# A change to a kernel

A Trainium2 kernel in raw Bass. Each change is traced through the code before it is run; then its result is given, and at the end why.

## The inputs

From the reference program:

~~~python
kernel_name = 'mk_gnn_ffn_d1_gnn_r16_01e7d6'
~~~

The reference program's inputs, by name, type and shape:

~~~text
x: float32 [625, 512]
src: int32 [10625]
dst: int32 [10625]
L0_gnn_eps: float32 []
L0_gnn_W1: float32 [512, 1024]
L0_gnn_b1: float32 [1024]
L0_gnn_g1: float32 [1024]
L0_gnn_be1: float32 [1024]
L0_gnn_W2: float32 [1024, 512]
L0_gnn_b2: float32 [512]
L0_gnn_g2: float32 [512]
L0_gnn_be2: float32 [512]
L0_ffn_Wr: float32 [512, 64]
L0_ffn_sWg: float32 [2, 512, 512]
L0_ffn_sWu: float32 [2, 512, 512]
L0_ffn_sWd: float32 [2, 512, 512]
L0_ffn_Wg: float32 [64, 512, 512]
L0_ffn_Wu: float32 [64, 512, 512]
L0_ffn_Wd: float32 [64, 512, 512]
~~~

## The kernel

This version passes the check below. Parts that the changes do not touch are left out, as marked.

~~~python
import concourse.bass as bass
from concourse import mybir
from contextlib import ExitStack
f32 = mybir.dt.float32
f32r = mybir.dt.float32r
bf16 = mybir.dt.bfloat16
i16 = mybir.dt.int16
i32 = mybir.dt.int32
u32 = mybir.dt.uint32
ALU = mybir.AluOpType
ACT = mybir.ActivationFunctionType
AX = mybir.AxisListType
def gnn_moe_kernel(nc, x_in, src_in, dst_in, eps_in, W1, b1, g1, be1, W2, b2, g2, be2,
                   Wr, sWg, sWu, sWd, Wg, Wu, Wd, out):
    N, D = x_in.shape
    NE = src_in.shape[0]
    H = W1.shape[1]
    E = Wg.shape[0]
    NS = sWg.shape[0]
    TOPK = 6
    EPS = 1e-5
    P = 125
    T = N // P
    C = NE // P
    assert N == T * P and NE == C * P and D == 512 and H == 2 * D and E == 64
    KD = D // 128
    KH = H // 128
    U = 11
    CP = -(-C // U) * U
    HALF = 314
    NP = 2 * HALF
    CAP = 88
    TILES = -(-N // CAP)
    ROWS = TILES * CAP
    DUMMY = N
    TAB = DUMMY + CAP
    MAXOV = 128
    NR = 9
    NSH = NS * T
    ITEM0 = 4 + 3 * NS
    ITEMS = ITEM0 + 3 * E
    ctx = ExitStack()
    with ctx:
        base = [-(-nc.sbuf_base // 64) * 64]
        def region(size):
            at = base[0]
            base[0] = at + -(-size // 64) * 64
            assert base[0] <= nc.sbuf_usable_end, base[0]
            return at
        class Region:
            def __init__(self, size):
                self.start, self.end = region(size), 0
                self.end = base[0]
                self.at = self.start
            def rewind(self):
                self.at = self.start
            def place(self, name, shape, dt):
                n = mybir.dt.size(dt)
                for s in shape[1:]:
                    n *= s
                t = nc.alloc_sbuf_tensor_at(name, shape, dt, offset=self.at)
                self.at += -(-n // 32) * 32
                assert self.at <= self.end, (name, self.at - self.end)
                return t
        rMisc = Region(11136)
        rX = Region(T * D * 4)
        rH0 = Region(T * D * 4)
        rAT = Region(T * N * 4)
        rHT = Region(2 * KD * NP * 4 + 64)
# ... lines 70 to 79 left out
        before = m("before", [P, P], bf16)
# ... lines 81 to 92 left out
        after = m("after", [C, 1], f32)
# ... lines 94 to 105 left out
        vtmp = m("vtmp", [128, T], f32)
        marks = m("marks", [1, T + 2], f32)
        bscale = m("bscale", [128, KH + KD], f32)
        bshift = m("bshift", [128, KH + KD], f32)
        ovrow = m("ovrow", [1, 2 * MAXOV + 1], i32)
        lidx = m("lidx", [CAP, 1], i32)
        gidx = [m(f"gidx{i}", [CAP, 1], i32) for i in range(2)]
        sidx = [m(f"sidx{i}", [CAP, 1], i32) for i in range(2)]
        wr_f = m("wr_f", [128, KD, E], f32)
        wr_hi = m("wr_hi", [128, KD, E], f32r)
        wr_lo = m("wr_lo", [128, KD, E], f32r)
        x_sb = rX.place("x_sb", [P, T, D], f32)
        h0 = rH0.place("h0", [P, T, D], f32)
        rH0.rewind()
# ... lines 120 to 147 left out
        ysb = [rWin.place(f"ysb{i}", [CAP, D], f32) for i in range(2)]
# ... lines 149 to 179 left out
        ocol = rOh.place("ocol", [128, 6], f32)
        idx_sb = rOh.place("idx_sb", [CAP, E], i32)
        gate_sb = rOh.place("gate_sb", [CAP, E], f32)
        lcol = rOh.place("lcol", [CAP, 2], f32)
        iota64 = rOh.place("iota64", [128, E], f32)
        rowoff = rOh.place("rowoff", [128, E], f32)
        rHT.rewind()
        src_i = rHT.place("src_i", [C, P], i32)
        dstf = rHT.place("dstf", [C, P], f32)
        srcf = rHT.place("srcf", [C, P], f32)
        zrows = rHT.place("zrows", [CAP, D], f32)
        dst_i = rHT.place("dst_i", [C, P], i32)
        ps = ctx.enter_context(nc.psum_tensor("ps", [128, 8, 512], f32))
        x_tab = nc.dram_tensor("x_tab", [TAB, D], f32, kind="Internal").ap()
        out_tab = nc.dram_tensor("out_tab", [TAB, D], f32, kind="Internal").ap()
        slots = nc.dram_tensor("slots", [E * ROWS, 2], f32, kind="Internal").ap()
        def sem(name):
            return ctx.enter_context(nc.semaphore(name))
        s_edges, s_x, s_vec, s_eps, s_wr = (sem(n) for n in
                                            ("edges_in", "x_in", "vectors_in", "eps_in", "router_in"))
        s_raw = [sem(f"raw_in{i}") for i in range(NR)]
        s_pre = sem("prefilled")
# ... lines 202 to 219 left out
        s_acc = sem("base_sum")
        s_hi, s_lo = sem("weights_hi"), sem("weights_lo")
        s_g, s_u, s_th, s_d, s_tx = (sem(n) for n in ("gate_product", "up_product", "h_T", "down_product", "x_T"))
        s_silu, s_mul, s_hhi, s_hlo, s_y = (sem(n) for n in ("silu_done", "h_done", "h_hi", "h_lo", "y_ready"))
        s_xg = [sem(f"x_gathered{i}") for i in range(2)]
        s_xhi, s_xlo = sem("x_hi"), sem("x_lo")
        s_col = sem("index_column")
        s_go = sem("indirect_let_through")
        s_tab, s_scat, s_lc, s_li, s_out = (sem(n) for n in (
            "out_tab_base", "y_added", "extra_slots_in", "extra_index", "out_done"))
        W1v = W1.rearrange("(k p) n -> p k n", p=128)
        W2v = W2.rearrange("(k p) n -> p k n", p=128)
        first = [W1v[:, :, 0:512], W1v[:, :, 512:1024], W2v[:, 0:KD, :], W2v[:, KD:KH, :]]
        for s in range(NS):
            first += [w[s].rearrange("(k p) n -> p k n", p=128) for w in (sWg, sWu, sWd)]
        experts = [w.rearrange("e (k p) n -> e p k n", p=128) for w in (Wg, Wu, Wd)]
        G_, U_, D_ = 1, 2, 0
        PAIRS = (E - 2) // 2
        SIX = 6
        ROUNDS = (E - 4) // SIX
        assert 3 * SIX % NR == 0 and SIX % 2 == 0 and ROUNDS * SIX == E - 4
        uses = [len([i for i in range(ITEMS) if i % NR == s]) for s in range(NR)]
        def item_of(r, j):
            return ITEM0 + 3 * j - 1 + r
        def slot_of(r, j):
            return item_of(r, j) % NR
        def count_of(r, j, i=None):
            first_round = 16 * (item_of(r, j) // NR + 1)
            return first_round if i is None else i * (16 * 3 * SIX // NR) + first_round
        block = ctx.enter_context(nc.Block())
        @block.sync
        def _(sp):
            sp.dma_start(dst_i[:], dst_in.rearrange("(c p) -> c p", p=P)).then_inc(s_edges, 16)
            sp.dma_start(src_i[:], src_in.rearrange("(c p) -> c p", p=P)).then_inc(s_edges, 16)
            sp.dma_start(x_sb[:], x_in.rearrange("(t p) d -> p t d", p=P)).then_inc(s_x, 16)
            for i in range(2):
                sp.dma_start(raw[i][:], first[i]).then_inc(s_raw[i], 16)
            sp.wait_ge(s_adj, T)
            for i in range(2, ITEM0):
                if i >= NR:
                    sp.wait_ge(s_lo, i - NR + 1)
                if i == 6:
                    sp.wait_ge(s_z, KH + KD)
                if i == 7:
                    sp.wait_ge(s_acc, 1)
                    sp.wait_ge(s_xtab, 16)
                if i == 8:
                    sp.wait_ge(s_dest, 1)
                sp.dma_start(raw[i % NR][:], first[i]).then_inc(s_raw[i % NR], 16)
            for r, i in ((0, ITEM0), (1, ITEM0 + 1)):
                sp.wait_ge(s_lo, i - NR + 1)
                sp.dma_start(raw[i % NR][:], experts[r][0]).then_inc(s_raw[i % NR], 16)
            def load_step(j, c):
                for r in range(3):
                    slot = slot_of(r, c)
                    sp.wait_ge(s_lo, item_of(r, j) - NR + 1)
                    sp.dma_start(raw[slot][:], experts[r][j if r < 2 else j - 1]).then_inc(s_raw[slot], 16)
            for j in range(1, 4):
                load_step(j, j)
            with sp.Fori(0, ROUNDS) as i:
                for c in range(4, 4 + SIX):
                    load_step(i * SIX + c, c)
            sp.wait_ge(s_lo, ITEMS - NR)
            sp.dma_start(raw[(ITEMS - 1) % NR][:], experts[2][E - 1]).then_inc(s_raw[(ITEMS - 1) % NR], 16)
            sp.wait_ge(s_ov, 1)
            total = sp.value_load(ovrow[0:1, 2 * MAXOV:2 * MAXOV + 1], min_val=0, max_val=MAXOV)
            with sp.If(total > 0):
                with sp.Fori(0, total) as o:
                    e = sp.value_load(ovrow[0:1, bass.ds(o, 1)], min_val=0, max_val=E - 1)
                    sp.wait_ge(s_lo, o * 3 + ITEMS)
                    for r in range(3):
                        sp.dma_start(raw[r][:], experts[r][e]).then_inc(s_raw[r], 16)
            sp.wait_ge(s_scat, total * 16 + 16 * E)
            sp.dma_start(out.rearrange("(a b) d -> a (b d)", b=5), out_tab[0:N, :].rearrange("(a b) d -> a (b d)", b=5)).then_inc(s_out, 16)
            sp.wait_ge(s_out, 16)
        @block.gpsimd
        def _(pool):
            g = nc.gpsimd
            g.iota(iota16[:], pattern=[[1, N]], base=0, channel_multiplier=0).then_inc(s_cst, 1)
            g.memset(ident[:], 0.0).then_inc(s_cst, 1)
            pool.wait_ge(s_cst, 2)
# ... lines 301 to 309 left out
            g.iota(lpre[:, :, 0], pattern=[[0, TILES], [1, CAP]], base=DUMMY, channel_multiplier=0,
                   **imp).then_inc(s_cst, 1)
            g.memset(zrows[:], 0.0).then_inc(s_cst, 1)
            pool.wait_ge(s_cst, 10)
            g.dma_start(slots.rearrange("(e r) v -> e (r v)", r=ROWS),
                        lpre[:].rearrange("e r v -> e (r v)")).then_inc(s_pre, 16)
            g.dma_start(x_tab[DUMMY:TAB, :], zrows[:]).then_inc(s_pre, 16)
            g.dma_start(out_tab[DUMMY:TAB, :], zrows[:]).then_inc(s_pre, 16)
            g.memset(before[:], 1.0).then_inc(s_cst, 1)
            pool.wait_ge(s_cst, 11)
            g.affine_select(out=before[:], in_=before[:], compare_op=ALU.is_gt, fill=0.0, base=0,
                            pattern=[[1, P]], channel_multiplier=-1).then_inc(s_cst, 1)
            g.memset(ones_b[:], 1.0).then_inc(s_cst, 1)
            pool.wait_ge(s_xn, T)
            g.dma_start(x_tab[0:N, :].rearrange("(t p) d -> p t d", p=P), xn[:]).then_inc(s_xtab, 16)
            pool.wait_ge(s_z, KH + KD)
            g.iota(iota64[:], pattern=[[1, E]], base=0, channel_multiplier=0, **imp).then_inc(s_cst, 1)
            g.iota(rowoff[:], pattern=[[ROWS, E]], base=0, channel_multiplier=0, **imp).then_inc(s_cst, 1)
            g.iota(pair[:, :, 0].rearrange("p (k t) -> p k t", t=T), pattern=[[0, TOPK], [P, T]], base=0,
                   channel_multiplier=1, **imp).then_inc(s_cst, 1)
            pool.wait_ge(s_dest, 1)
            pool.wait_ge(s_cst, 16)
            pool.wait_ge(s_pre, 48)
            for n in range(TOPK * T):
                g.indirect_dma_start(out=slots, out_offset=bass.IndirectOffsetOnAxis(ap=dest_i[:, n:n + 1].bitcast(u32), axis=0),
                                     in_=pair[:, n, :], in_offset=None).then_inc(s_sct, 16)
            pool.wait_ge(s_sct, 16 * TOPK * T)
            g.dma_start(ltile[:], slots.rearrange("(e r) v -> e r v", r=ROWS)[:, 0:CAP, :]).then_inc(s_lst, 16)
            pool.wait_ge(s_xtab, 16)
            pool.wait_ge(s_idx, 1)
            def gather(j, h, copies):
                g.tensor_copy(gidx[h][:], idx_sb[:, bass.ds(j, 1)]).then_inc(s_col, 1)
                pool.wait_ge(s_col, copies)
                pool.sem_inc(s_go, 1)
                g.indirect_dma_start(out=xg[h][:], out_offset=None, in_=x_tab,
                                     in_offset=bass.IndirectOffsetOnAxis(ap=gidx[h][:].bitcast(u32), axis=0)
                                     ).then_inc(s_xg[h], 16)
            def scatter(j, h, copies):
                g.tensor_copy(sidx[h][:], idx_sb[:, bass.ds(j, 1)]).then_inc(s_col, 1)
                pool.wait_ge(s_col, copies)
                pool.wait_ge(s_y, j + (NSH + 1))
                if not isinstance(j, int) or j >= 1:
                    pool.wait_ge(s_scat, j * 16)
                pool.sem_inc(s_go, 1)
                g.indirect_dma_start(out=out_tab, out_offset=bass.IndirectOffsetOnAxis(ap=sidx[h][:].bitcast(u32), axis=0),
                                     in_=ysb[h][:], in_offset=None, compute_op=ALU.add).then_inc(s_scat, 16)
            gather(0, 0, 1)
            gather(1, 1, 2)
            pool.wait_ge(s_y, NSH)
            g.dma_start(out_tab[0:N, :].rearrange("(t p) d -> p t d", p=P), x_sb[:]).then_inc(s_tab, 16)
            pool.wait_ge(s_tab, 16)
            pool.wait_ge(s_tx, 1)
            gather(2, 0, 3)
            pool.wait_ge(s_tx, 2)
            gather(3, 1, 4)
            pool.wait_ge(s_tx, 3)
            gather(4, 0, 5)
            scatter(0, 0, 6)
            with pool.Fori(0, (E - 6) // 2) as i:
                for h in range(2):
                    pool.wait_ge(s_tx, i * 2 + (h + 4))
                    gather(i * 2 + (5 + h), 1 - h, i * 4 + (7 + 2 * h))
                    scatter(i * 2 + (1 + h), 1 - h, i * 4 + (8 + 2 * h))
            pool.wait_ge(s_tx, E - 2)
            gather(E - 1, 1, 2 * E - 5)
            for j in range(E - 5, E):
                scatter(j, j % 2, E + j + 1)
            pool.wait_ge(s_scat, 16 * E)
            pool.wait_ge(s_ov, 1)
            total = pool.value_load(ovrow[0:1, 2 * MAXOV:2 * MAXOV + 1], min_val=0, max_val=MAXOV)
            with pool.If(total > 0):
                with pool.Fori(0, total) as o:
                    at = pool.value_load(ovrow[0:1, bass.ds(o + MAXOV, 1)], min_val=0, max_val=E * ROWS - CAP)
                    g.dma_start(lcol[:], slots[bass.ds(at, CAP), :]).then_inc(s_lc, 16)
                    pool.wait_ge(s_li, o + 1)
                    pool.sem_inc(s_go, 1)
                    g.indirect_dma_start(out=xg[0][:], out_offset=None, in_=x_tab,
                                         in_offset=bass.IndirectOffsetOnAxis(ap=lidx[:, 0:1].bitcast(u32), axis=0)
                                         ).then_inc(s_xg[0], 16)
                    pool.wait_ge(s_y, o + (NSH + E + 1))
                    pool.sem_inc(s_go, 1)
                    g.indirect_dma_start(out=out_tab, out_offset=bass.IndirectOffsetOnAxis(ap=lidx[:, 0:1].bitcast(u32), axis=0),
                                         in_=ysb[0][:], in_offset=None, compute_op=ALU.add).then_inc(s_scat, 16)
                    pool.wait_ge(s_scat, o * 16 + 16 * (E + 1))
        @block.scalar
        def _(act):
            sc = nc.scalar
            at = 0
            for v, k in ((b1, KH), (g1, KH), (be1, KH), (b2, KD), (g2, KD), (be2, KD)):
                act.dma_start(vrows[at:at + k, :], v.rearrange("(k p) -> k p", p=128)).then_inc(s_vec, 16)
# ... lines 400 to 404 left out
            def split_hi(slot, use, buf):
                act.wait_ge(s_raw[slot], use)
                sc.activation(wt_hi[buf][:], raw[slot][:], ACT.Copy).then_inc(s_hi, 1)
            def a_copy(b):
                act.wait_ge(s_adj, b + 1)
                if b == 0:
                    act.wait_ge(s_pre, 48)
                else:
                    act.wait_ge(s_aT, b)
                q = 2 * (b % 2)
                sc.activation(ablk[:, 0:4 * P], ps[0:P, q, 0:4 * P], ACT.Copy).then_inc(s_ac, 1)
                sc.activation(ablk[:, 4 * P:N], ps[0:P, q + 1, 0:P], ACT.Copy).then_inc(s_ac, 1)
            def at_copy(b):
                act.wait_ge(s_aT, b + 1)
                if b >= 2:
                    act.wait_ge(s_agg, b - 1)
                sc.activation(aT[b % 2][:, 0:4, :], ps[0:P, 4, 0:4 * P].rearrange("p (s n) -> p s n", s=4),
                              ACT.Copy).then_inc(s_atc, 1)
                sc.activation(aT[b % 2][:, 4, :], ps[0:P, 7, 0:P], ACT.Copy).then_inc(s_atc, 1)
            def agg_hi(b):
                act.wait_ge(s_agg, b + 1)
                sc.activation(hT_hi[:, :, b * P:(b + 1) * P],
                              ps[:, 5, 0:KD * P].rearrange("p (k n) -> p k n", k=KD), ACT.Copy).then_inc(s_hhiT, 1)
# ... lines 428 to 442 left out
            def z_copy(i, dst, bias):
                act.wait_ge(s_z, i + 1)
                q = 2 * (i % 2)
                sc.activation(dst.rearrange("p (h n) -> p h n", h=2), ps[:, q:q + 2, 0:HALF], ACT.Identity,
                              bias=vcols[:, bias:bias + 1]).then_inc(s_zc, 1)
# ... lines 448 to 493 left out
            def silu(J, h, m_):
                act.wait_ge(s_g, J + 1)
                if not isinstance(J, int) or J >= 2:
                    act.wait_ge(s_th, J - 1)
                sc.activation(hs[h][0:m_, :], ps[0:m_, 0, :], ACT.Silu).then_inc(s_silu, 1)
            def h_hi(J, m_):
                act.wait_ge(s_th, J + 1)
                if not isinstance(J, int) or J >= 1:
                    act.wait_ge(s_d, J)
                sc.activation(hTj_hi[:, :, 0:m_], ps[:, 3, 0:KD * m_].rearrange("p (k n) -> p k n", k=KD),
                              ACT.Copy).then_inc(s_hhi, 1)
# ... lines 505 to 521 left out
            def x_hi(j, h):
                act.wait_ge(s_tx, j + 1)
                if not isinstance(j, int) or j >= 2:
                    act.wait_ge(s_u, j + (NSH - 1))
                sc.activation(xT_hi[h][:], ps[:, 5, 0:KD * CAP].rearrange("p (k n) -> p k n", k=KD),
                              ACT.Copy).then_inc(s_xhi, 1)
            def y_copy(j, h, gate):
                act.wait_ge(s_d, j + (NSH + 1))
                if not isinstance(j, int) or j >= 2:
                    act.wait_ge(s_scat, j * 16 - 16)
                sc.activation(ysb[h][:], ps[0:CAP, 2, :], ACT.Copy, scale=gate).then_inc(s_y, 1)
            x_hi(0, 0)
            h_hi(NSH - 1, P)
            def step(j, c, i=None):
                J = j + NSH
                h = c % 2
                silu(J, h, CAP)
                if c > 0:
                    h_hi(J - 1, CAP)
                if c < E - 1:
                    x_hi(j + 1, 1 - h)
                    split_hi(slot_of(0, c + 1), count_of(0, c + 1, i), G_)
                    act.wait_ge(s_u, J + 1)
                    split_hi(slot_of(1, c + 1), count_of(1, c + 1, i), U_)
                    act.wait_ge(s_d, J)
                    split_hi(slot_of(2, c + 1), count_of(2, c + 1, i), D_)
                else:
                    act.wait_ge(s_d, J)
                    split_hi((ITEMS - 1) % NR, 16 * uses[(ITEMS - 1) % NR], D_)
                if c > 0:
                    y_copy(j - 1, 1 - h, gate_sb[:, bass.ds(j - 1, 1)])
            for j in range(3):
                step(j, j)
            with act.Fori(0, ROUNDS) as i:
                for c in range(3, 3 + SIX):
                    step(i * SIX + c, c, i)
            step(E - 1, E - 1)
            h_hi(NSH + E - 1, CAP)
            y_copy(E - 1, 1, gate_sb[:, E - 1:E])
            act.wait_ge(s_ov, 1)
            total = act.value_load(ovrow[0:1, 2 * MAXOV:2 * MAXOV + 1], min_val=0, max_val=MAXOV)
            with act.If(total > 0):
                with act.Fori(0, total) as o:
                    for r, buf in enumerate((G_, U_, D_)):
                        act.wait_ge(s_raw[r], o * 16 + 16 * (uses[r] + 1))
                        act.wait_ge(s_d, o + (NSH + E))
                        sc.activation(wt_hi[buf][:], raw[r][:], ACT.Copy).then_inc(s_hi, 1)
                    x_hi(o + E, 0)
                    silu(o + (NSH + E), 0, CAP)
                    h_hi(o + (NSH + E), CAP)
                    act.wait_ge(s_scat, o * 16 + 16 * E)
                    y_copy(o + E, 0, lcol[:, 1:2])
        @block.vector
        def _(dve):
            v = nc.vector
            n_v = [0]
            def link(ins):
                n_v[0] += 1
                ins.then_inc(s_v, 1)
                dve.wait_ge(s_v, n_v[0])
# ... lines 582 to 595 left out
            link(v.tensor_scalar(after[:], pidx[0:C, :], 1.0, None, ALU.add))
            v.tensor_scalar(bounds[:, 0:T], touch[:], fromend[:], None, ALU.mult).then_inc(s_bnd, 1)
            v.tensor_scalar(bounds[:, T:2 * T], touch[:], after[:], None, ALU.mult).then_inc(s_bnd, 1)
            dve.wait_ge(s_edgeT, 1)
            v.tensor_copy(dcol[:, 0:C], ps[0:P, 6, 0:C])
            link(v.tensor_copy(scol[:, 0:C], ps[0:P, 6, C:2 * C]))
            def sources(a, b):
                for c in range(a, b):
                    v.tensor_scalar(oh[:, c, :], iota16[0:P, :], scol[:, c:c + 1], None, ALU.is_equal).then_inc(s_oh, 1)
            FIRST = 2
            sources(0, 9)
            dve.wait_ge(s_bndT, 1)
            v.tensor_reduce(bmax[:], ps[0:2 * T, 7, 0:C], axis=AX.X, op=ALU.max).then_inc(s_bmx, 1)
            sources(9, FIRST * U)
            dve.wait_ge(s_bmxT, 1)
# ... lines 611 to 629 left out
            def more_sources(b):
                made = FIRST if b == 0 else dve.value_load(brow_i[0:1, 2 * T + b - 1:2 * T + b],
                                                           min_val=FIRST, max_val=CP // U)
                want = dve.value_load(brow_i[0:1, 2 * T + b:2 * T + b + 1], min_val=FIRST, max_val=CP // U)
                with dve.If(want > made):
                    with dve.Fori(0, want - made) as i:
                        for u in range(U):
                            c = nc.s_assert_within((i + made) * U + u, u, CP - U + u,
                                                   skip_runtime_bounds_check_because="groups made <= CP / U")
                            v.tensor_scalar(oh[:, bass.ds(c, 1), :].rearrange("p a n -> p (a n)"), iota16[0:P, :],
                                            scol[:, bass.ds(c, 1)], None, ALU.is_equal).then_inc(s_oh, 1)
            def windows(b):
                lo = dve.value_load(brow_i[0:1, b:b + 1], min_val=0, max_val=C - 1)
                n = dve.value_load(brow_i[0:1, T + b:T + b + 1], min_val=1, max_val=CP // U)
                if b >= 1:
                    dve.wait_ge(s_adj, b)
                with dve.Fori(0, n) as i:
                    c = nc.s_assert_within(lo + i * U, 0, CP - U,
                                           skip_runtime_bounds_check_because="lo + U n <= CP")
                    v.tensor_tensor(win[:, bass.ds(i * U, U), :],
                                    iota16[0:P, b * P:(b + 1) * P].unsqueeze(1).broadcast_to([P, U, P]),
                                    dcol[:, bass.ds(c, U)].unsqueeze(2).broadcast_to([P, U, P]),
                                    ALU.is_equal).then_inc(s_win, 1)
            def newton(n, m_):
                link(v.reciprocal(rstd[0:m_, 0:n], vroot[0:m_, 0:n]))
                link(v.tensor_tensor(vtmp[0:m_, 0:n], rstd[0:m_, 0:n], rstd[0:m_, 0:n], ALU.mult))
                link(v.tensor_tensor(vtmp[0:m_, 0:n], vtmp[0:m_, 0:n], veps[0:m_, 0:n], ALU.mult))
                link(v.tensor_scalar(vtmp[0:m_, 0:n], vtmp[0:m_, 0:n], -0.5, 1.5, ALU.mult, ALU.add))
                link(v.tensor_tensor(rstd[0:m_, 0:n], rstd[0:m_, 0:n], vtmp[0:m_, 0:n], ALU.mult))
            def layernorm(dst, src, roots, done):
# ... lines 660 to 664 left out
                link(v.memset(marks[:, T:T + 1], 0.0))
                v.tensor_scalar(veps[0:P, :], mv[0:P, :, 1], EPS, None, ALU.add).then_inc(s_var, 1)
                dve.wait_ge(s_root, roots)
                newton(T, P)
# ... lines 669 to 684 left out
            def at_diag(b):
                dve.wait_ge(s_atc, 2 * b + 2)
                sl = aT[b % 2][:, b, :]
                v.scalar_tensor_tensor(sl, ident[0:P, 0:P], eps1[:], sl, ALU.mult, ALU.add).then_inc(s_at, 1)
            def agg_lo(b):
                dve.wait_ge(s_hhiT, b + 1)
                v.tensor_tensor(hT_lo[:, :, b * P:(b + 1) * P],
                                ps[:, 5, 0:KD * P].rearrange("p (k n) -> p k n", k=KD),
                                hT_hi[:, :, b * P:(b + 1) * P].bitcast(f32), ALU.subtract).then_inc(s_hT, 1)
            def split_lo(slot, i, buf):
                dve.wait_ge(s_hi, i + 2)
                v.tensor_tensor(wt_lo[buf][:], raw[slot][:], wt_hi[buf][:].bitcast(f32),
                                ALU.subtract).then_inc(s_lo, 1)
            dve.wait_ge(s_pre, 48)
            v.memset(hT_hi[:, :, N:NP].bitcast(f32), 0.0)
            v.memset(hT_lo[:, :, N:NP].bitcast(f32), 0.0)
            for b in range(2, T):
                if b >= 3:
                    more_sources(b)
                    windows(b)
                at_diag(b - 2)
                if b >= 3:
                    agg_lo(b - 3)
            v.tensor_tensor(x_sb[:], x_sb[:], h0[:], ALU.add).then_inc(s_v, 1)
            n_v[0] += 1
            at_diag(T - 2)
# ... lines 711 to 717 left out
            def bn_stats_of(z, i):
                dve.wait_ge(s_zc, i + 1)
                v.bn_stats(st6[:, 0, :], z[:, 0:HALF])
                link(v.bn_stats(st6[:, 1, :], z[:, HALF:N]))
                link(v.bn_aggr(mv[:, 0, :], st6[:, 0:2, :].rearrange("p a b -> p (a b)")))
                v.tensor_scalar(veps[:, 0:1], mv[:, 0, 1:2], EPS, None, ALU.add).then_inc(s_var, 1)
            def bn_scale(i, gam, bet):
                dve.wait_ge(s_root, i + 2)
                newton(1, 128)
                link(v.tensor_tensor(bscale[:, i:i + 1], rstd[:, 0:1], vcols[:, gam:gam + 1], ALU.mult))
                link(v.tensor_tensor(vtmp[:, 0:1], mv[:, 0, 0:1], bscale[:, i:i + 1], ALU.mult))
                v.tensor_tensor(bshift[:, i:i + 1], vcols[:, bet:bet + 1], vtmp[:, 0:1], ALU.subtract).then_inc(s_sc, 1)
# ... lines 730 to 740 left out
            def x1_piece(d):
                q = 4 + 2 * (d % 2)
                dve.wait_ge(s_h2T, d + 1)
                v.tensor_tensor(x_sb[:, 0:4, d * 128:(d + 1) * 128], x_sb[:, 0:4, d * 128:(d + 1) * 128],
                                ps[0:P, q, :].rearrange("p (t n) -> p t n", t=4), ALU.add)
                v.tensor_tensor(x_sb[:, 4, d * 128:(d + 1) * 128], x_sb[:, 4, d * 128:(d + 1) * 128],
                                ps[0:P, q + 1, 0:128], ALU.add).then_inc(s_x1, 1)
            bn_stats_of(z2[:, 0, :], KH)
            for d in range(KD):
# ... lines 750 to 787 left out
            def route_mask():
                dve.wait_ge(s_cst, 16)
                link(v.tensor_tensor(ohk[:], iota64[0:P, :].unsqueeze(1).unsqueeze(1).broadcast_to([P, TOPK, T, E]),
                                     top8f[:, :, 0:TOPK].rearrange("p t k -> p k t").unsqueeze(3)
                                     .broadcast_to([P, TOPK, T, E]), ALU.is_equal))
                with nc.allow_low_precision(reason="sums of zeros and at most a single one"):
                    v.tensor_reduce(maskb[:], ohk[:].rearrange("p k t e -> p t e k"), axis=AX.X,
                                    op=ALU.add).then_inc(s_mask, 1)
            def route_dest():
                dve.wait_ge(s_pos, 1)
                link(v.tensor_tensor(slotv[:], ps[0:P, 6, 0:T * E].rearrange("p (t e) -> p t e", t=T),
                                     rowoff[0:P, :].unsqueeze(1).broadcast_to([P, T, E]), ALU.add))
                for k in range(TOPK):
                    v.tensor_tensor(prod[:, k, :, :], ohk[:, k, :, :], slotv[:], ALU.mult)
                link(v.memset(marks[:, T:T + 1], 0.0))
                link(v.tensor_reduce(dest[:], prod[:], axis=AX.X, op=ALU.add))
                v.tensor_copy(dest_i[:], dest[:].rearrange("p k t -> p (k t)")).then_inc(s_dest, 1)
# ... lines 805 to 820 left out
            def route_rows():
                dve.wait_ge(s_ovT, 1)
                v.tensor_copy(ovrow[:, 0:2 * MAXOV], ps[0:1, 4, 0:2 * MAXOV])
                link(v.tensor_copy(ovrow[:, 2 * MAXOV:2 * MAXOV + 1], incl[0:1, E - 1:E]))
                v.memset(marks[:, T + 1:T + 2], 0.0).then_inc(s_ov, 1)
            def route_index():
                dve.wait_ge(s_lstT, 1)
                link(v.tensor_copy(gate_sb[:], ps[0:CAP, 4, E:2 * E]))
                v.tensor_copy(idx_sb[:], ps[0:CAP, 4, 0:E]).then_inc(s_idx, 1)
            def mult(J, h, m_):
                dve.wait_ge(s_silu, J + 1)
                dve.wait_ge(s_u, J + 1)
                v.tensor_tensor(hs[h][0:m_, :], hs[h][0:m_, :], ps[0:m_, 1, :], ALU.mult).then_inc(s_mul, 1)
            def h_lo(J, m_):
                dve.wait_ge(s_hhi, J + 1)
                v.tensor_tensor(hTj_lo[:, :, 0:m_], ps[:, 3, 0:KD * m_].rearrange("p (k n) -> p k n", k=KD),
                                hTj_hi[:, :, 0:m_].bitcast(f32), ALU.subtract).then_inc(s_hlo, 1)
            def y_add(q):
                dve.wait_ge(s_d, q + 1)
                if q == 0:
                    dve.wait_ge(s_acc, 1)
                if q >= T:
                    dve.wait_ge(s_y, q - T + 1)
                v.tensor_tensor(x_sb[:, q % T, :], x_sb[:, q % T, :], ps[0:P, 2, :], ALU.add).then_inc(s_y, 1)
            plan = {0: route_top, 1: route_mask, 2: route_dest, 3: route_extra, 5: route_rows, 8: route_index}
            for q in range(NSH):
# ... lines 847 to 861 left out
            def x_lo(j, h):
                dve.wait_ge(s_xhi, j + 1)
                v.tensor_tensor(xT_lo[h][:], ps[:, 5, 0:KD * CAP].rearrange("p (k n) -> p k n", k=KD),
                                xT_hi[h][:].bitcast(f32), ALU.subtract).then_inc(s_xlo, 1)
# ... lines 866 to 869 left out
            def step(j, c):
                J = j + NSH
                h = c % 2
                if c > 0:
                    h_lo(J - 1, CAP)
                if c < E - 1:
                    x_lo(j + 1, 1 - h)
                    split_lo(slot_of(0, c + 1), item_of(0, j + 1), G_)
                    mult(J, h, CAP)
                    split_lo(slot_of(1, c + 1), item_of(1, j + 1), U_)
                    split_lo(slot_of(2, c + 1), item_of(2, j + 1), D_)
                else:
                    mult(J, h, CAP)
                    split_lo((ITEMS - 1) % NR, ITEMS - 1, D_)
# ... lines 884 to 888 left out
            step(E - 1, E - 1)
            h_lo(NSH + E - 1, CAP)
            total = dve.value_load(ovrow[0:1, 2 * MAXOV:2 * MAXOV + 1], min_val=0, max_val=MAXOV)
            with dve.If(total > 0):
                with dve.Fori(0, total) as o:
                    dve.wait_ge(s_lc, o * 16 + 16)
                    dve.wait_ge(s_scat, o * 16 + 16 * E)
                    v.tensor_copy(lidx[:], lcol[:, 0:1]).then_inc(s_li, 1)
                    for r, buf in enumerate((G_, U_, D_)):
                        split_lo(r, o * 3 + (ITEMS + r), buf)
                    x_lo(o + E, 0)
                    mult(o + (NSH + E), 0, CAP)
                    h_lo(o + (NSH + E), CAP)
        @block.tensor
        def _(pe):
            t_ = nc.tensor
            pe.wait_ge(s_cst, 3)
            pe.wait_ge(s_edgef, 2)
            t_.transpose(ps[0:P, 6, 0:C], dstf[:], ident[0:C, 0:C])
            t_.transpose(ps[0:P, 6, C:2 * C], srcf[:], ident[0:C, 0:C]).then_inc(s_edgeT, 1)
# ... lines 909 to 912 left out
            NV = 3 * (KH + KD)
# ... lines 914 to 943 left out
            def a_transpose(b):
                pe.wait_ge(s_ac, 2 * b + 2)
                if b >= 1:
                    pe.wait_ge(s_atc, 2 * b)
                for s in range(T):
                    o = ps[0:P, 4, s * P:(s + 1) * P] if s < 4 else ps[0:P, 7, 0:P]
                    last = t_.transpose(o, ablk[:, s * P:(s + 1) * P], ident[0:P, 0:P])
                last.then_inc(s_aT, 1)
            def aggregate(b):
                pe.wait_ge(s_at, b + 1)
                pe.wait_ge(s_h0, T)
                if b >= 1:
                    pe.wait_ge(s_hT, b)
                for d in range(KD):
                    for s in range(T):
                        last = t_.matmul(ps[:, 5, d * P:(d + 1) * P], h0[:, s, d * 128:(d + 1) * 128],
                                         aT[b % 2][:, s, :], start=(s == 0), stop=(s == T - 1))
                last.then_inc(s_agg, 1)
# ... lines 962 to 970 left out
            def split_product(outs, terms, relu=False):
                n = len(terms)
                for k, (ah, al, bh, bl) in enumerate(terms):
                    if relu:
                        pe.wait_ge(s_rlo, k + 1)
                        if k == KD:
                            pe.wait_ge(s_lo, 4)
                    for p_, (a, b) in enumerate(((ah, bh), (ah, bl), (al, bh))):
                        for o, r in zip(outs, b):
                            last = t_.matmul(o, a, r, start=(k == 0 and p_ == 0), stop=(k == n - 1 and p_ == 2))
                return last
            def halves(t, k):
                return [t[:, k, 0:HALF], t[:, k, HALF:NP]]
# ... lines 984 to 995 left out
            def h2_transpose(d):
                q = 4 + 2 * (d % 2)
                pe.wait_ge(s_r, KH + d + 1)
                if d >= 2:
                    pe.wait_ge(s_x1, d - 1)
                for t in range(T):
                    last = t_.transpose(ps[0:P, q + t // 4, (t % 4) * 128:(t % 4 + 1) * 128],
                                        z2[:, d, t * P:(t + 1) * P], ident[:])
                last.then_inc(s_h2T, 1)
# ... lines 1005 to 1038 left out
            def product(bank, m_, lhi, llo, buf, done):
                split_product([ps[0:m_, bank, :]],
                              [(lhi(k), llo(k), [wt_hi[buf][:, k, :]], [wt_lo[buf][:, k, :]])
                               for k in range(KD)]).then_inc(done, 1)
            def gate(J, m_, lhi, llo):
                if not isinstance(J, int) or J >= 1:
                    pe.wait_ge(s_silu, J)
                product(0, m_, lhi, llo, G_, s_g)
            def up(J, m_, lhi, llo):
                if not isinstance(J, int) or J >= 1:
                    pe.wait_ge(s_mul, J)
                product(1, m_, lhi, llo, U_, s_u)
            def h_transpose(J, h, m_):
                pe.wait_ge(s_mul, J + 1)
                if not isinstance(J, int) or J >= 1:
                    pe.wait_ge(s_hlo, J)
                for k in range(KD):
                    last = t_.transpose(ps[:, 3, k * m_:(k + 1) * m_], hs[h][0:m_, k * 128:(k + 1) * 128],
                                        ident[0:m_, 0:m_])
                last.then_inc(s_th, 1)
            def down(J, m_):
                pe.wait_ge(s_hlo, J + 1)
                if not isinstance(J, int) or J >= 1:
                    pe.wait_ge(s_y, J)
                product(2, m_, lambda k: hTj_hi[:, k, 0:m_], lambda k: hTj_lo[:, k, 0:m_], D_, s_d)
            def positions():
                pe.wait_ge(s_mask, 1)
                for t in range(T):
                    for s in range(t + 1):
                        last = t_.matmul(ps[0:P, 6, t * E:(t + 1) * E], before[:] if s == t else ones_b[:, 0:P],
                                         maskb[:, s, :], start=(s == 0), stop=(s == t))
                for s in range(T):
                    last = t_.matmul(ps[:, 7, 0:E], ones_b[:], maskb[:, s, :], start=(s == 0), stop=(s == T - 1))
                last.then_inc(s_pos, 1)
            def extra_rows():
                pe.wait_ge(s_ovc, 1)
                pe.wait_ge(s_exp, T)
                for r in range(2):
                    last = t_.transpose(ps[0:1, 4, r * MAXOV:(r + 1) * MAXOV], ocol[:, r:r + 1], ident[:])
                last.then_inc(s_ovT, 1)
            def list_columns():
                pe.wait_ge(s_lst, 16)
                pe.wait_ge(s_ov, 1)
                for r in range(2):
                    last = t_.transpose(ps[0:CAP, 4, r * E:(r + 1) * E], ltile[:, :, r], ident[0:E, 0:E])
                last.then_inc(s_lstT, 1)
            def x_transpose(j, h, use):
                pe.wait_ge(s_xg[h], use)
                if not isinstance(j, int) or j >= 1:
                    pe.wait_ge(s_xlo, j)
                for k in range(KD):
                    last = t_.transpose(ps[:, 5, k * CAP:(k + 1) * CAP], xg[h][:, k * 128:(k + 1) * 128],
                                        ident[0:CAP, 0:CAP])
                last.then_inc(s_tx, 1)
# ... lines 1093 to 1123 left out
            def step(j, h, hn, xuse, first_=False, last_=False):
                J = j + NSH
                i = item_of(0, j)
                if first_:
                    pe.wait_ge(s_lo, ITEM0 + 1)
                else:
                    pe.wait_ge(s_lo, i + 1)
                if first_:
                    pe.wait_ge(s_xlo, 1)
                else:
                    pe.wait_ge(s_xlo, j + 1)
                lhi = lambda k: xT_hi[h][:, k, :]
                llo = lambda k: xT_lo[h][:, k, :]
                gate(J, CAP, lhi, llo)
                if not first_:
                    h_transpose(J - 1, hn, CAP)
                if not last_:
                    x_transpose(j + 1, hn, xuse)
                if first_:
                    pe.wait_ge(s_lo, ITEM0 + 2)
                else:
                    pe.wait_ge(s_lo, i + 2)
                up(J, CAP, lhi, llo)
                if not first_:
                    pe.wait_ge(s_lo, i + 3)
                    down(J - 1, CAP)
# ... lines 1150 to 1169 left out
_INS = ['x', 'src', 'dst', 'L0_gnn_eps', 'L0_gnn_W1', 'L0_gnn_b1', 'L0_gnn_g1', 'L0_gnn_be1', 'L0_gnn_W2',
        'L0_gnn_b2', 'L0_gnn_g2', 'L0_gnn_be2', 'L0_ffn_Wr', 'L0_ffn_sWg', 'L0_ffn_sWu', 'L0_ffn_sWd',
        'L0_ffn_Wg', 'L0_ffn_Wu', 'L0_ffn_Wd']
def kernel(**inputs):
# ... lines 1174 to 1179 left out
    for name in _INS:
# ... lines 1181 to 1184 left out
        args.append(nc.dram_tensor(f"in_{name}", a.shape, _mybir.dt.from_np(a.dtype), kind="ExternalInput").ap())
    n, d = inputs['x'].shape
    args.append(nc.dram_tensor("out_0", (n, d), _mybir.dt.float32, kind="ExternalOutput").ap())
# ... lines 1188 to 1191 left out
~~~

## The check

Each version is built for the chip and then run in the instruction-level simulator with its race detector on. The run must end, and the outputs must be finite and agree with the reference within bounds. A version can fail by a data race, a semaphore race, a deadlock, NaN or inf, wrong values, a read of memory that it has not written, or a refusal by the build. The simulator fills memory that was never written with NaN and refuses most reads of bytes that still belong to an earlier tile. The race detector takes semaphore waits and drains, with what follows from them, as order. Queue order serves between TensorE's matmuls and transposes, except in the row-tile case below; on another engine it does not order a compute instruction's write after an earlier compute instruction's read, whatever the distance. It also counts as data races, when nothing orders them, two engines on one PSUM bank and 32-partition quadrant, reads included; two matmuls from different row tiles of one tiling mode into one bank and quadrant; and two Pool instructions in which different Q7 cores both read or both write the same 16 partitions, the cores being counted from each operand's start partition. A wait on an engine's compute instruction covers its earlier compute instructions. Most reads of SBUF or PSUM bytes last written under another tensor's name are refused, padding included.

## Change 1, to the kernel above

~~~diff
--- before.py
+++ after.py
@@ -37,6 +37,7 @@
     MAXOV = 128
     NR = 9
     NSH = NS * T
+    PRE = 6 * 16
     ITEM0 = 4 + 3 * NS
     ITEMS = ITEM0 + 3 * E
     ctx = ExitStack()
@@ -183,15 +184,18 @@
         lcol = rOh.place("lcol", [CAP, 2], f32)
         iota64 = rOh.place("iota64", [128, E], f32)
         rowoff = rOh.place("rowoff", [128, E], f32)
+        rH0.rewind()
+        rAT.rewind()
+        sums = [rH0.place("sum0", [P, T, D], f32), rAT.place("sum1", [P, T, D], f32)]
         rHT.rewind()
         src_i = rHT.place("src_i", [C, P], i32)
         dstf = rHT.place("dstf", [C, P], f32)
         srcf = rHT.place("srcf", [C, P], f32)
-        zrows = rHT.place("zrows", [CAP, D], f32)
+        zrows = rHT.place("zrows", [P, D], f32)
         dst_i = rHT.place("dst_i", [C, P], i32)
         ps = ctx.enter_context(nc.psum_tensor("ps", [128, 8, 512], f32))
         x_tab = nc.dram_tensor("x_tab", [TAB, D], f32, kind="Internal").ap()
-        out_tab = nc.dram_tensor("out_tab", [TAB, D], f32, kind="Internal").ap()
+        out_tab = [nc.dram_tensor(f"out_tab{i}", [TAB, D], f32, kind="Internal").ap() for i in range(2)]
         slots = nc.dram_tensor("slots", [E * ROWS, 2], f32, kind="Internal").ap()
         def sem(name):
             return ctx.enter_context(nc.semaphore(name))
@@ -225,8 +229,10 @@
         s_xhi, s_xlo = sem("x_hi"), sem("x_lo")
         s_col = sem("index_column")
         s_go = sem("indirect_let_through")
-        s_tab, s_scat, s_lc, s_li, s_out = (sem(n) for n in (
-            "out_tab_base", "y_added", "extra_slots_in", "extra_index", "out_done"))
+        s_scat = [sem(f"y_added{i}") for i in range(2)]
+        s_sum = [sem(f"sums_in{i}") for i in range(2)]
+        s_fin0, s_fin, s_lc, s_li, s_out = (sem(n) for n in (
+            "out_tile_half", "out_tile", "extra_slots_in", "extra_index", "out_done"))
         W1v = W1.rearrange("(k p) n -> p k n", p=128)
         W2v = W2.rearrange("(k p) n -> p k n", p=128)
         first = [W1v[:, :, 0:512], W1v[:, :, 512:1024], W2v[:, 0:KD, :], W2v[:, KD:KH, :]]
@@ -289,9 +295,14 @@
                     sp.wait_ge(s_lo, o * 3 + ITEMS)
                     for r in range(3):
                         sp.dma_start(raw[r][:], experts[r][e]).then_inc(s_raw[r], 16)
-            sp.wait_ge(s_scat, total * 16 + 16 * E)
-            sp.dma_start(out.rearrange("(a b) d -> a (b d)", b=5), out_tab[0:N, :].rearrange("(a b) d -> a (b d)", b=5)).then_inc(s_out, 16)
-            sp.wait_ge(s_out, 16)
+            sp.wait_ge(s_scat[1], 8 * E)
+            sp.wait_ge(s_scat[0], total * 16 + 8 * E)
+            sp.dma_start(sums[0][:], out_tab[0][0:N, :].rearrange("(t p) d -> p t d", p=P)).then_inc(s_sum[0], 16)
+            sp.dma_start(sums[1][:], out_tab[1][0:N, :].rearrange("(t p) d -> p t d", p=P)).then_inc(s_sum[1], 16)
+            for t in range(T):
+                sp.wait_ge(s_fin, t + 1)
+                sp.dma_start(out[t * P:(t + 1) * P, :], x_sb[:, t, :]).then_inc(s_out, 16)
+            sp.wait_ge(s_out, 16 * T)
         @block.gpsimd
         def _(pool):
             g = nc.gpsimd
@@ -313,8 +324,11 @@
             pool.wait_ge(s_cst, 10)
             g.dma_start(slots.rearrange("(e r) v -> e (r v)", r=ROWS),
                         lpre[:].rearrange("e r v -> e (r v)")).then_inc(s_pre, 16)
-            g.dma_start(x_tab[DUMMY:TAB, :], zrows[:]).then_inc(s_pre, 16)
-            g.dma_start(out_tab[DUMMY:TAB, :], zrows[:]).then_inc(s_pre, 16)
+            g.dma_start(x_tab[DUMMY:TAB, :], zrows[0:CAP, :]).then_inc(s_pre, 16)
+            for tab in out_tab:
+                g.dma_start(tab[0:N, :].rearrange("(t p) d -> p t d", p=P),
+                            zrows[:].unsqueeze(1).broadcast_to([P, T, D])).then_inc(s_pre, 16)
+                g.dma_start(tab[DUMMY:TAB, :], zrows[0:CAP, :]).then_inc(s_pre, 16)
             g.memset(before[:], 1.0).then_inc(s_cst, 1)
             pool.wait_ge(s_cst, 11)
             g.affine_select(out=before[:], in_=before[:], compare_op=ALU.is_gt, fill=0.0, base=0,
@@ -329,7 +343,7 @@
                    channel_multiplier=1, **imp).then_inc(s_cst, 1)
             pool.wait_ge(s_dest, 1)
             pool.wait_ge(s_cst, 16)
-            pool.wait_ge(s_pre, 48)
+            pool.wait_ge(s_pre, PRE)
             for n in range(TOPK * T):
                 g.indirect_dma_start(out=slots, out_offset=bass.IndirectOffsetOnAxis(ap=dest_i[:, n:n + 1].bitcast(u32), axis=0),
                                      in_=pair[:, n, :], in_offset=None).then_inc(s_sct, 16)
@@ -344,37 +358,35 @@
                 g.indirect_dma_start(out=xg[h][:], out_offset=None, in_=x_tab,
                                      in_offset=bass.IndirectOffsetOnAxis(ap=gidx[h][:].bitcast(u32), axis=0)
                                      ).then_inc(s_xg[h], 16)
-            def scatter(j, h, copies):
+            def scatter(j, h, copies, before):
                 g.tensor_copy(sidx[h][:], idx_sb[:, bass.ds(j, 1)]).then_inc(s_col, 1)
                 pool.wait_ge(s_col, copies)
                 pool.wait_ge(s_y, j + (NSH + 1))
-                if not isinstance(j, int) or j >= 1:
-                    pool.wait_ge(s_scat, j * 16)
+                if not isinstance(before, int) or before >= 1:
+                    pool.wait_ge(s_scat[h], before * 16)
                 pool.sem_inc(s_go, 1)
-                g.indirect_dma_start(out=out_tab, out_offset=bass.IndirectOffsetOnAxis(ap=sidx[h][:].bitcast(u32), axis=0),
-                                     in_=ysb[h][:], in_offset=None, compute_op=ALU.add).then_inc(s_scat, 16)
+                g.indirect_dma_start(out=out_tab[h], out_offset=bass.IndirectOffsetOnAxis(ap=sidx[h][:].bitcast(u32), axis=0),
+                                     in_=ysb[h][:], in_offset=None, compute_op=ALU.add).then_inc(s_scat[h], 16)
             gather(0, 0, 1)
             gather(1, 1, 2)
-            pool.wait_ge(s_y, NSH)
-            g.dma_start(out_tab[0:N, :].rearrange("(t p) d -> p t d", p=P), x_sb[:]).then_inc(s_tab, 16)
-            pool.wait_ge(s_tab, 16)
             pool.wait_ge(s_tx, 1)
             gather(2, 0, 3)
             pool.wait_ge(s_tx, 2)
             gather(3, 1, 4)
             pool.wait_ge(s_tx, 3)
             gather(4, 0, 5)
-            scatter(0, 0, 6)
+            scatter(0, 0, 6, 0)
             with pool.Fori(0, (E - 6) // 2) as i:
                 for h in range(2):
                     pool.wait_ge(s_tx, i * 2 + (h + 4))
                     gather(i * 2 + (5 + h), 1 - h, i * 4 + (7 + 2 * h))
-                    scatter(i * 2 + (1 + h), 1 - h, i * 4 + (8 + 2 * h))
+                    scatter(i * 2 + (1 + h), 1 - h, i * 4 + (8 + 2 * h), i + h)
             pool.wait_ge(s_tx, E - 2)
             gather(E - 1, 1, 2 * E - 5)
             for j in range(E - 5, E):
-                scatter(j, j % 2, E + j + 1)
-            pool.wait_ge(s_scat, 16 * E)
+                scatter(j, j % 2, E + j + 1, j // 2)
+            pool.wait_ge(s_scat[0], 8 * E)
+            pool.wait_ge(s_scat[1], 8 * E)
             pool.wait_ge(s_ov, 1)
             total = pool.value_load(ovrow[0:1, 2 * MAXOV:2 * MAXOV + 1], min_val=0, max_val=MAXOV)
             with pool.If(total > 0):
@@ -388,9 +400,9 @@
                                          ).then_inc(s_xg[0], 16)
                     pool.wait_ge(s_y, o + (NSH + E + 1))
                     pool.sem_inc(s_go, 1)
-                    g.indirect_dma_start(out=out_tab, out_offset=bass.IndirectOffsetOnAxis(ap=lidx[:, 0:1].bitcast(u32), axis=0),
-                                         in_=ysb[0][:], in_offset=None, compute_op=ALU.add).then_inc(s_scat, 16)
-                    pool.wait_ge(s_scat, o * 16 + 16 * (E + 1))
+                    g.indirect_dma_start(out=out_tab[0], out_offset=bass.IndirectOffsetOnAxis(ap=lidx[:, 0:1].bitcast(u32), axis=0),
+                                         in_=ysb[0][:], in_offset=None, compute_op=ALU.add).then_inc(s_scat[0], 16)
+                    pool.wait_ge(s_scat[0], o * 16 + 8 * E + 16)
         @block.scalar
         def _(act):
             sc = nc.scalar
@@ -408,7 +420,7 @@
             def a_copy(b):
                 act.wait_ge(s_adj, b + 1)
                 if b == 0:
-                    act.wait_ge(s_pre, 48)
+                    act.wait_ge(s_pre, PRE)
                 else:
                     act.wait_ge(s_aT, b)
                 q = 2 * (b % 2)
@@ -525,10 +537,10 @@
                     act.wait_ge(s_u, j + (NSH - 1))
                 sc.activation(xT_hi[h][:], ps[:, 5, 0:KD * CAP].rearrange("p (k n) -> p k n", k=KD),
                               ACT.Copy).then_inc(s_xhi, 1)
-            def y_copy(j, h, gate):
+            def y_copy(j, h, gate, before):
                 act.wait_ge(s_d, j + (NSH + 1))
-                if not isinstance(j, int) or j >= 2:
-                    act.wait_ge(s_scat, j * 16 - 16)
+                if not isinstance(before, int) or before >= 1:
+                    act.wait_ge(s_scat[h], before * 16)
                 sc.activation(ysb[h][:], ps[0:CAP, 2, :], ACT.Copy, scale=gate).then_inc(s_y, 1)
             x_hi(0, 0)
             h_hi(NSH - 1, P)
@@ -549,7 +561,8 @@
                     act.wait_ge(s_d, J)
                     split_hi((ITEMS - 1) % NR, 16 * uses[(ITEMS - 1) % NR], D_)
                 if c > 0:
-                    y_copy(j - 1, 1 - h, gate_sb[:, bass.ds(j - 1, 1)])
+                    y_copy(j - 1, 1 - h, gate_sb[:, bass.ds(j - 1, 1)],
+                           (c - 1) // 2 if i is None else i * (SIX // 2) + (c - 1) // 2)
             for j in range(3):
                 step(j, j)
             with act.Fori(0, ROUNDS) as i:
@@ -557,7 +570,7 @@
                     step(i * SIX + c, c, i)
             step(E - 1, E - 1)
             h_hi(NSH + E - 1, CAP)
-            y_copy(E - 1, 1, gate_sb[:, E - 1:E])
+            y_copy(E - 1, 1, gate_sb[:, E - 1:E], (E - 1) // 2)
             act.wait_ge(s_ov, 1)
             total = act.value_load(ovrow[0:1, 2 * MAXOV:2 * MAXOV + 1], min_val=0, max_val=MAXOV)
             with act.If(total > 0):
@@ -569,8 +582,7 @@
                     x_hi(o + E, 0)
                     silu(o + (NSH + E), 0, CAP)
                     h_hi(o + (NSH + E), CAP)
-                    act.wait_ge(s_scat, o * 16 + 16 * E)
-                    y_copy(o + E, 0, lcol[:, 1:2])
+                    y_copy(o + E, 0, lcol[:, 1:2], o + E // 2)
         @block.vector
         def _(dve):
             v = nc.vector
@@ -695,7 +707,7 @@
                 dve.wait_ge(s_hi, i + 2)
                 v.tensor_tensor(wt_lo[buf][:], raw[slot][:], wt_hi[buf][:].bitcast(f32),
                                 ALU.subtract).then_inc(s_lo, 1)
-            dve.wait_ge(s_pre, 48)
+            dve.wait_ge(s_pre, PRE)
             v.memset(hT_hi[:, :, N:NP].bitcast(f32), 0.0)
             v.memset(hT_lo[:, :, N:NP].bitcast(f32), 0.0)
             for b in range(2, T):
@@ -892,13 +904,20 @@
             with dve.If(total > 0):
                 with dve.Fori(0, total) as o:
                     dve.wait_ge(s_lc, o * 16 + 16)
-                    dve.wait_ge(s_scat, o * 16 + 16 * E)
+                    dve.wait_ge(s_scat[0], o * 16 + 8 * E)
                     v.tensor_copy(lidx[:], lcol[:, 0:1]).then_inc(s_li, 1)
                     for r, buf in enumerate((G_, U_, D_)):
                         split_lo(r, o * 3 + (ITEMS + r), buf)
                     x_lo(o + E, 0)
                     mult(o + (NSH + E), 0, CAP)
                     h_lo(o + (NSH + E), CAP)
+            dve.wait_ge(s_sum[0], 16)
+            for t in range(T):
+                v.tensor_tensor(x_sb[:, t, :], x_sb[:, t, :], sums[0][:, t, :], ALU.add).then_inc(s_fin0, 1)
+            dve.wait_ge(s_sum[1], 16)
+            for t in range(T):
+                dve.wait_ge(s_fin0, t + 1)
+                v.tensor_tensor(x_sb[:, t, :], x_sb[:, t, :], sums[1][:, t, :], ALU.add).then_inc(s_fin, 1)
         @block.tensor
         def _(pe):
             t_ = nc.tensor
~~~

### Trace

1. The hunks, in order.
 - `PRE = 6 * 16` is a new constant.
 - `sums` adds two `[P, T, D]` views in the rewound `rH0` and `rAT`. `zrows` grows from CAP to P partitions. `out_tab` becomes two DRAM tables.
 - `s_tab` goes. `s_scat` becomes a pair, and the pair `s_sum`, `s_fin0` and `s_fin` are new.
 - SP's tail loads both tables and stores `x_sb` tile by tile.
 - Pool zeroes both tables, its waits move from 48 to `PRE`, and the `x_sb` base write is removed.
 - `scatter` takes `before` and uses table and semaphore `h`. The overflow scatters use table 0.
 - ACT's `a_copy` and `y_copy` waits change. The overflow wait moves into `y_copy`.
 - DVE's `s_pre` and overflow waits change, and a final summing tail is added.

2. Shapes: P = 125, D = 512, E = 64. The rearranges need N = 625 and T = 5 for the region sizes printed. `sum0` needs 5·512·4 = 10240 bytes, exactly `rH0`. `sum1` needs 10240 of the 5·625·4 = 12500 bytes in `rAT`. Both fit. `zrows` keeps 2048 bytes per partition, so `rHT` does not grow.

3. Is `PRE` the true count? The DMAs on `s_pre` are slots, the x_tab dummy rows, then two per table: 1 + 1 + 4 = 6, hence 96. All three printed waits use `PRE`, so no wait depends on which of the concurrent DMAs ends first. The memset covers all of `zrows`, and `pool.wait_ge(s_cst, 10)` follows it. The broadcast is on the source side, which the Trainium skill's DMA page allows ("A source may repeat"). `zrows` shares bytes with `hT_hi`; ACT and DVE wait for `PRE` before writing there. Closed.

4. Are the tables initialised before the first scatter? Pool waits `s_pre` at `PRE` before the slot scatters, and `scatter(0, 0, 6, 0)` comes later. Rows 0..624 and 625..712 are both zeroed. Closed.

5. The base write is gone. Nothing may name `s_tab` any more; its only printed wait was Pool's own, removed with it. Gathers 2 and 3 may now start before `s_y` reaches NSH. Gathers 2 to 4 still wait `s_tx` 1, 2 and 3, so `xg[0]` is rewritten only after transpose 0 has read it, and `gidx[0]` only after gather 0 landed. Closed by those `s_tx` waits.

6. Values of `before` in `scatter`.
 - Loop i = 0: j = 1, buffer 1, before 0; j = 2, buffer 0, before 1 (scatter 0).
 - i = 14: j = 29, buffer 1, before 14 (1, 3, …, 27); j = 30, buffer 0, before 15.
 - i = 28: j = 57, before 28; j = 58, before 29.
 - Tail: 59 gives 29, 60 gives 30, 63 gives 31.

 Every count equals the earlier scatters on that table, so accumulates into one table are serial. The `s_col` counts still run on: 122 at loop end, 123 for gather 63, 124 for scatter 59.

7. `y_copy` values. In ACT step c, `y_copy(j-1, ...)` has before (c−1)//2, plus 3i in the loop. For i = 0, c = 3: expert 2, buffer 0, before 1. For i = 1, c = 4: expert 9, buffer 1, before 3 + 1 = 4, the scatters 1, 3, 5, 7. The last is expert 63, before 31. Overflow gives o + 32 on buffer 0. `ysb` is therefore not rewritten while its scatter reads it. No cyclic wait appears: scatter j needs y j, and y j needs scatter j−2.

8. The index buffer `sidx[h]` is also reused every second scatter. What orders its overwrite? The lines are `g.tensor_copy(sidx[h][:], idx_sb[...])`, and only afterwards `pool.wait_ge(s_y, j + (NSH + 1))` and `pool.wait_ge(s_scat[h], before * 16)`.
 Before the change, scatter j−1 waited `s_scat >= (j-1)*16`, which meant scatters 0..j−2 had completed. That protected scatter j's copy into the same `sidx[h]`.
 Now scatter j−1 waits on the other semaphore only.

9. Trace of the tail, which has no gathers between. Scatter 59 issues its DMA, with offsets from `sidx[1]`. Scatter 60 copies into `sidx[0]`, waits `s_col` 125, waits for y 60, waits `s_scat[0] >= 480`, and issues. Scatter 61 then copies into `sidx[1]`. Scatter 59's completion would be `s_scat[1] = 480`, first waited by Pool in scatter 61 after that copy. Could y 60 imply it? `y_copy(60)` waits `s_scat[0] >= 30*16`, scatter 58. `y_copy(61)` does wait `s_scat[1] >= 480`, but Pool waits for y 61 only after the copy.

10. The same in a loop trip, j = 2i+1+h. Before the copy, the gather waits `s_tx >= j+3`, so transpose j+2 in PE step j+1 is done. That needs `x_lo(j+1)`, `silu` and `mult` of j, and the gate split of j+1, none of which needs ACT's `y_copy(j-1)` in its step j. Scatter j−1 does wait for y j−1, which implies only scatter j−3. No path carries scatter j−2's completion. First case: scatter 2's copy into `sidx[0]` against scatter 0's DMA.

11. Does Pool's own order close it? The `s_col` wait on a later `tensor_copy` covers earlier Pool instructions, so if the offsets are read wholly by the Pool instruction while it makes descriptors, the read is covered. If the offsets belong to the asynchronous DMA, its semaphore orders the read, not the `s_col` wait. The Trainium skill's DMA page gives the completion semaphore as the ordering an author has; it does not say when an indirect DMA is finished with its offsets. The overflow's `lidx` is rewritten only after `s_scat`, and `gidx` only after the gather landed. `sidx` alone has lost such a wait.

12. SP tail: `s_scat[1] >= 512` and `s_scat[0] >= total*16 + 512` mean 32 scatters each plus overflow. Everything older in `rH0` and `rAT` is consumed before the last y, hence before these scatters. Lines placing other tenants are left out.

13. DVE tail: `s_sum[0] >= 16`, five adds, then `s_fin0 >= t+1` before each second add, which orders the same-engine read after write. `x_sb` was last written by `y_add`, ordered through `s_y`, the scatters and `s_sum`. SP stores tile t after `s_fin >= t+1`, while DVE writes other tiles. `s_out` reaches 80 = 16·T. All operands are SBUF fp32, so legal. The result is base plus both tables, only regrouped.

14. Overflow: Pool waits both semaphores at 512, uses table 0, and waits `o*16 + 528`. DVE's `lidx` write waits `o*16 + 512`. These agree.

15. Weighing: counts, spaces, waits and values all close. The one open place is the copy into `sidx[h]`, which has lost the completion wait of scatter j−2; scatter 2 against scatter 0 is met first. The forecast is a data race there. The doubt is whether the offset read counts as Pool's own, which the `s_col` waits would cover.

Verdict before the run: it fails with a data race (chance of passing: 45 in 100).

### Result

The version failed with a data race.

~~~text
RaceCondition: Single-core race (core 0)
WRITE(sidx0_89) without proper synchronization with prior op READ(sidx0_89) that updates y_added0 to 16, but this WRITE only waited on y_added0 >= 0.
Prior Instruction I-585 :  PL DMACopy out=[dt.float32@out_tab0_set:[[512, 713], [1, 512]]] in=[dt.float32@ysb0_118_set:[[512, 88], [1, 512]], dt.uint32@sidx0_89_set:[[1, 88], [1, 1]], R[Pool_last_index_583]] queue=qPoolDynamic mode=Copy oob_is_err=True cce_op=AluOpType.add single_packet=False ant_dge_precooked=False  update:S[y_added0]+=16
Current Instruction I-647 :  PL TensorCopy out=[dt.int32@sidx0_89_set:[[1, 88], [1, 1]]] in=[dt.int32@idx_sb_158_set:R[Pool_tmp_652][[64, 88], [1, 1]]]  update:S[index_column]++1
~~~

## Trying a fix

Steps 8 to 11 found it, case included. I-647 is scatter 2's `g.tensor_copy(sidx[h][:], ...)` and I-585 is scatter 0's DMA, which reads `sidx0_89` until `y_added0` reaches 16; the copy precedes its own wait. The repair puts the `s_scat[h]` wait ahead of the copy.

~~~diff
--- before.py
+++ after.py
@@ -360,9 +360,9 @@
                                      ).then_inc(s_xg[h], 16)
             def scatter(j, h, copies, before):
+                if not isinstance(before, int) or before >= 1:
+                    pool.wait_ge(s_scat[h], before * 16)
                 g.tensor_copy(sidx[h][:], idx_sb[:, bass.ds(j, 1)]).then_inc(s_col, 1)
                 pool.wait_ge(s_col, copies)
                 pool.wait_ge(s_y, j + (NSH + 1))
-                if not isinstance(before, int) or before >= 1:
-                    pool.wait_ge(s_scat[h], before * 16)
                 pool.sem_inc(s_go, 1)
                 g.indirect_dma_start(out=out_tab[h], out_offset=bass.IndirectOffsetOnAxis(ap=sidx[h][:].bitcast(u32), axis=0),
~~~

For every scatter, `before` counts all earlier scatters on that table, so the last DMA that read `sidx[h]` has completed before the copy. The moved wait still precedes the accumulate, and it asks for no later scatter, so it adds no cycle. No count or space changes. The remaining risk is a fault hidden behind this one, chiefly the new `sums` views over left-out tenants of `rH0` and `rAT`, or the overflow path. Chance of passing: 87 in 100.

The patched version passed the check.

The pass confirms that scatter j−2's completion, waited before the copy into `sidx[h]`, removes the reported race, and that no hidden fault fails the check. Whether the drawn inputs take the overflow path is not printed, so the pass need not speak for that path; the patched version was not run on a chip. The patch cures the fault. It gives up only the overlap of that copy with scatter j−2; both tables and both semaphores stay. `gidx` and `lidx` need no mending.

## Why change 1 failed

The deciding rule comes from the message: an indirect DMA's offsets are a read by the DMA, ended by its completion semaphore. Before the change the single `s_scat` supplied that order one scatter early: scatter 1 waited for 16, so scatter 0 was complete before the next copy into its index buffer.

Whether a chip would be harmed is unclear: the Trainium skill's DMA page has Q7 cores compute the descriptors of a Pool DMA, and when the offsets have been read is left open here.

The trace in hindsight. Steps 8 to 10 decided it and hold. The result settles the doubt left open in step 11: the `s_col` wait does not cover the offset read.

Step 12 left the other tenants of `rH0` and `rAT` to omitted lines; the patched version keeps that tail and passes.

To carry over. When one completion semaphore is split in two, list every buffer whose reuse the old chain of waits protected, index columns included, and check that before the overwrite, not after it, there stands a wait on the right half or another wait from which the reader's completion follows.
